# A change to a kernel

A Trainium2 kernel in raw Bass. Each change is traced through the code before it is run; then its result is given, and at the end why.

## The inputs

From the reference program:

~~~python
kernel_name = 'mk_seq_preln_d1_jaxref_r8_34f60e'
_drawn_inputs = setup_inputs
def setup_inputs(seed: int=0):
    np.random.seed(seed)
    _w = jnp.asarray
    def _L0_attn_setup():
        import jax, jax.numpy as jnp
        import numpy as np
        EPS = 1e-05
        NUM_HEADS = 16
        FEATURE_DIM = 16
        CHUNK = 64
        def _phi(x):
            f = x.shape[-1]
            return (x[..., :, None] * x[..., None, :]).reshape(*x.shape[:-1], f * f)
        key = jax.random.key(seed)
        ks = jax.random.split(key, 5)
        b, l, d = (4, 256, 128)
        h, f = (NUM_HEADS, FEATURE_DIM)
        hd = d // h
        scale = 0.02
        return {'hidden_states': jax.random.normal(ks[0], (b, l, d), jnp.float32), 'Wq': jax.random.normal(ks[1], (d, h * f), jnp.float32) * scale, 'Wk': jax.random.normal(ks[2], (d, h * f), jnp.float32) * scale, 'Wv': jax.random.normal(ks[3], (d, h * hd), jnp.float32) * scale, 'Wo': jax.random.normal(ks[4], (h * hd, d), jnp.float32) * scale}
    _L0_attn_in = _L0_attn_setup()
    def _L0_ffn_setup():
        import jax, jax.numpy as jnp
        import numpy as np
        B, S, D, E, K = (4, 256, 128, 8, 2)
        H = 4 * D
        key = jax.random.key(seed)
        ks = jax.random.split(key, 4)
        sc = lambda n: 1.0 / np.sqrt(n)
        return {'x': jax.random.normal(ks[0], (B, S, D), jnp.float32), 'gate_w': jax.random.normal(ks[1], (D, E), jnp.float32) * sc(D), 'gate_b': jnp.zeros((E,), jnp.float32), 'w1': jax.random.normal(ks[2], (E, D, H), jnp.float32) * sc(D), 'b1': jnp.zeros((E, H), jnp.float32), 'w2': jax.random.normal(ks[3], (E, H, D), jnp.float32) * sc(H), 'b2': jnp.zeros((E, D), jnp.float32)}
    _L0_ffn_in = _L0_ffn_setup()
    _d = {'L0_attn_hidden_states': _L0_attn_in['hidden_states'], 'L0_attn_Wq': _L0_attn_in['Wq'], 'L0_attn_Wk': _L0_attn_in['Wk'], 'L0_attn_Wv': _L0_attn_in['Wv'], 'L0_attn_Wo': _L0_attn_in['Wo'], 'L0_ffn_gate_w': _L0_ffn_in['gate_w'], 'L0_ffn_gate_b': _L0_ffn_in['gate_b'], 'L0_ffn_w1': _L0_ffn_in['w1'], 'L0_ffn_b1': _L0_ffn_in['b1'], 'L0_ffn_w2': _L0_ffn_in['w2'], 'L0_ffn_b2': _L0_ffn_in['b2']}
    _x0 = _d['L0_attn_hidden_states']
    _d['L0_attn_hidden_states'] = jax.random.normal(jax.random.fold_in(jax.random.key(seed), 1), (16, 256, 128), dtype=_x0.dtype)
    del _x0
    return _d
def setup_inputs(seed=0):
    import zlib
    import numpy as np
    out = dict(_drawn_inputs(seed))
    spreads = {'L0_ffn_gate_b': (0.0, 0.1), 'L0_ffn_b1': (0.0, 0.1), 'L0_ffn_b2': (0.0, 0.1)}
    factors = {}
    for name, (base, spread) in spreads.items():
        noise = np.random.default_rng([zlib.crc32(name.encode()), seed]).standard_normal(out[name].shape)
        drawn = base * np.exp(spread * noise) if base else spread * noise
        out[name] = jnp.asarray(drawn.astype(out[name].dtype))
    for name, factor in factors.items():
        out[name] = (out[name] * factor).astype(out[name].dtype)
    return out
~~~

## The kernel

This version passes the check below. Parts that the changes do not touch are left out, as marked.

~~~python
import math
import numpy as np
import concourse.bass as bass
from concourse import mybir
from contextlib import ExitStack
def after(engine, semaphore, count):
    if not (isinstance(count, int) and count <= 0):
        engine.wait_ge(semaphore, count)
def attention_moe_kernel(nc, x, Wq, Wk, Wv, Wo, gate_w, gate_b, w1, b1, w2, b2, out):
    fp32 = mybir.dt.float32
    bf16 = mybir.dt.bfloat16
    i32 = mybir.dt.int32
# ... lines 13 to 15 left out
    NB, L, D = x.shape
    P = 128
    NTK = L // P
    H, F, HD = 16, 16, 8
    E, _, FF = w1.shape
    FC = FF // P
# ... lines 22 to 26 left out
    HG = P // F
    NG = H // HG
    GROUPS = 4
    GH = H // GROUPS
    STRIP = 32
    SUB = 16
    SW = L + P
    PAIR = 2
    NP = NB // PAIR
    PT = PAIR * NTK
    DE = D + E
# ... lines 38 to 49 left out
    WIDE = WORDS * PACK
# ... lines 51 to 53 left out
    with ctx:
        def sb(name, shape, dt=fp32):
            return ctx.enter_context(nc.sbuf_tensor(name, shape, dt))
        def sem(name):
            return ctx.enter_context(nc.semaphore(name))
        wq_sb = sb("wq_sb", [P, H * F])
        wk_sb = sb("wk_sb", [P, H * F])
        wv_sb = sb("wv_sb", [P, DE])
        wo_sb = sb("wo_sb", [P, DE])
        woT = sb("woT", [P, D])
        gw_sb = sb("gw_sb", [P, E])
# ... lines 65 to 71 left out
        centre = sb("centre", [P, P])
        before = sb("before", [P, P], bf16)
        ones = sb("ones", [P, P], bf16)
        minus_half = sb("minus_half", [P, PAIR, NTK])
        parity_i = sb("parity_i", [P, 1], i32)
        parity = sb("parity", [P, 2])
        number1_i = sb("number1_i", [P, E], i32)
        number1 = sb("number1", [P, E])
        ties = sb("ties", [P, E, E])
        base = sb("base", [P, E])
        pad_rows = sb("pad_rows", [P, PADDED, ROWW])
        tile_i = sb("tile_i", [1, WIDE], i32)
        tile_no = sb("tile_no", [1, WIDE])
        tile_row = sb("tile_row", [1, WIDE])
        upto = sb("upto", [1, E, E])
# ... lines 87 to 93 left out
        xn = [sb(f"xn{i}", [P, NTK, D]) for i in range(2)]
        xnT = [sb(f"xnT{i}", [P, L]) for i in range(2)]
        q_sb = [sb(f"q_sb{i}", [P, NG * L]) for i in range(2)]
        k_sb = [[sb(f"k_sb{i}{r}", [P, NG * L]) for r in range(2)] for i in range(2)]
        v_ext = [sb(f"v_ext{i}", [P, NTK, 2, H // 2, STRIP]) for i in range(2)]
        scores = [sb(f"scores{g}", [P, GH, 3, P]) for g in range(GROUPS)]
        u_sb = sb("u_sb", [P, L // STRIP, NG, 2, SUB])
        den = sb("den", [P, NG * L // STRIP, 2])
        rden = sb("rden", [P, NG * L // STRIP, 2])
        o_sb = sb("o_sb", [P, L // STRIP, NG, 2, HD])
        oT = sb("oT", [P, L])
# ... lines 105 to 135 left out
        step_b = sb("step_b", [1, E])
        tile_row_b = sb("tile_row_b", [1, WIDE])
        xr = [sb(f"xr{i}", [P, ROWW]) for i in range(XR)]
        xw = [sb(f"xw{i}", [P, D]) for i in range(2)]
        xwT = [sb(f"xwT{i}", [P, P]) for i in range(XWT)]
        hT = [sb(f"hT{i}", [P, FF]) for i in range(2)]
        y_sb = [sb(f"y_sb{i}", [P, D]) for i in range(Y)]
        sc = ctx.enter_context(nc.psum_tensor("sc", [P, GH, 512], fp32))
# ... lines 144 to 149 stand in the diff
        wk_in = sem("wk_in")
        wq_in = sem("wq_in")
        wo_in = sem("wo_in")
        wv_in = sem("wv_in")
        gate_in = sem("gate_in")
        bias_in = sem("bias_in")
        moe_w = sem("moe_w")
        pads_in = [sem(f"pads_in{i}") for i in range(REGION // (PADDED * P) + 1)]
        pool_const = sem("pool_const")
        pool_step = sem("pool_step")
        dve_const = sem("dve_const")
        gate_step = sem("gate_step")
        gate_made = sem("gate_made")
# ... lines 163 to 170 left out
        q_done = sem("q_done")
        k_done = sem("k_done")
        half_q = sem("half_q")
        half_k = sem("half_k")
        half_q_ready = sem("half_q_ready")
        half_k_ready = [sem(f"half_k_ready{r}") for r in range(2)]
        q_ready = sem("q_ready")
        k_ready = [sem(f"k_ready{r}") for r in range(2)]
# ... lines 179 to 222 left out
        CORE, LATE, TAIL, LOGITS, CHOICE, SEND = 1, 2, 3, 4, 5, 6
# ... lines 224 to 226 left out
        def pair_of(p, lag):
            return (p - lag) // PAIR if 0 <= p - lag < NB and (p - lag) % PAIR == 0 else None
        def ln1_count(b):
            return b + 1 if b < PAIR else b // PAIR + PAIR
        def of_pair(t, k):
            return t[:, PAIR * k:PAIR * k + PAIR]
# ... lines 233 to 243 left out
            if t >= 0:
                engine.wait_ge(y_out[t % Y], 16 * (t // Y + 1))
        block = ctx.enter_context(nc.Block(no_gpsimd_drain=True))
        @block.sync
        def _(sp):
            def load_x(b):
                sp.dma_start(rows[:, b, :, 0:D], x[b].rearrange("(j p) d -> p j d", p=P)).then_inc(x_in[b], 16)
# ... lines 251 to 258 stand in the diff
            sp.dma_start(gb_sb[:, :], gate_b.partition_broadcast(P)).then_inc(bias_in, 16)
            for b in range(6, NB):
                load_x(b)
            sp.dma_start(w2_sb[:, :].rearrange("p (e c n) -> p e c n", e=E, c=FC),
                         w2.rearrange("e (c f) n -> f e c n", c=FC)).then_inc(moe_w, 16)
            sp.dma_start(b1_rows[:, :], b1.rearrange("e (c f) -> (e c) f", f=P)).then_inc(moe_w, 16)
            sp.dma_start(b2_sb[:, :], b2.rearrange("e n -> (e n)").partition_broadcast(P)).then_inc(moe_w, 16)
            sp.wait_ge(pool_const, 1)
            regions = region[0:E * REGION, :].rearrange("(e r) w -> e r w", e=E)
            for i in range(REGION // (PADDED * P)):
                lo = PADDED * P * i
                sp.dma_start(regions[:, lo:lo + PADDED * P, :].rearrange("e (p k) w -> p e (k w)", p=P),
                             pad_rows[:, :, :].rearrange("p k w -> p (k w)").unsqueeze(1)
                             .broadcast_to([P, E, PADDED * ROWW])).then_inc(pads_in[i], 16)
            sp.dma_start(region[E * REGION:E * REGION + P, :], pad_rows[:, 0, :]).then_inc(pads_in[-1], 16)
            def load_w1(t, e):
                after(sp, up_done, t - W1 + 1)
                sp.dma_start(w1_t[t % W1][:, :], w1[bass.ds(e, 1)].rearrange("e d n -> d (e n)")
                             ).then_inc(w1_in[t % W1], 16)
            def load_rows(t, row):
                written(sp, t - XR)
                sp.dma_start(xr[t % XR][:, :], region[bass.ds(row, P), :]).then_inc(xr_in[t % XR], 16)
            e = experts(sp, 0)
            row = loaded(sp, row_i[0][0:1, 0:WAVE], E * REGION)
            for t in range(4):
                load_w1(t, e[t])
            sp.wait_ge(rows_out[0], 16 * EARLY * PT)
# ... lines 286 to 291 left out
            e = e + experts(sp, 1)
            LEAD, SOME = 4, 4
            def places(t):
                t -= WAVE
                return loaded(sp, row_i[1][0:1, t:min(t + SOME, TILES - WAVE)], E * REGION)
            row = row + places(WAVE)
            for padded in pads_in:
                sp.wait_ge(padded, 16)
            sp.wait_ge(rows_out[1], 16 * (NP - EARLY) * PT)
# ... lines 301 to 303 left out
                        row = row + places(n)
                    load_rows(n, row[n])
                    if n == WAVE:
                        load_w1(t, e[t])
                if t > WAVE:
                    load_w1(t, e[t])
            for t in range(TILES - Y, TILES):
# ... lines 311 to 330 stand in the diff
                nc.scalar.activation(scores[g][:, :, :, :].rearrange("p c a t -> p c (a t)"), sc[:, :, 0:SW],
                                     ACT.Square, scale=Q_SCALE).then_inc(squared, 1)
            def exponent(k):
                act.wait_ge(shifted_ready, k + 1)
                after(act, onehot_ready, k)
                nc.scalar.activation(expo[:, :, :], shifted[:, :, :], ACT.Exp).then_inc(expo_ready, 1)
            def copy_xnT(b):
                act.wait_ge(tn_done, b + 1)
                after(act, v_done, b - 1)
                nc.scalar.copy(xnT[b % 2][:, :], p6[:, 0:L]).then_inc(xnT_ready, 1)
            def copy_q(b):
                act.wait_ge(q_done, b + 1)
                after(act, scored, GROUPS * (b - 1))
                nc.scalar.copy(q_sb[b % 2][:, :], p6[:, :]).then_inc(q_ready, 1)
            def part_k(b):
                act.wait_ge(k_done, b + 1)
                after(act, scored, GROUPS * (b - 1))
                nc.scalar.activation(k_sb[b % 2][0][:, :], p5[:, :], ACT.Copy, scale=parity[:, 0:1]).then_inc(k_ready[0], 1)
            def place_v(b):
                act.wait_ge(v_done, b + 1)
                after(act, av_done, GROUPS * (b - 1))
                for r in range(2):
                    ins = nc.scalar.copy(
                        v_ext[b % 2][:, :, r, :, SUB * r:SUB * r + HD],
                        projected[:, :, 0:D].rearrange("p j (x r d) -> p j x r d", r=2, d=HD)[:, :, :, r, :])
# ... lines 356 to 403 stand in the diff
            def copy_xwT(t):
                act.wait_ge(xwt_done, t + 1)
                after(act, up_done, t - XWT + 1)
                nc.scalar.copy(xwT[t % XWT][:, :], xw_bank[:, 0:P]).then_inc(xwT_ready, 1)
            def normalise(t):
                act.wait_ge(xr_in[t % XR], 16 * (t // XR + 1))
                after(act, xwt_done, t - 1)
                nc.scalar.activation(xw[t % 2][:, :], xr[t % XR][:, 0:D], ACT.Identity, bias=xr[t % XR][:, MEAN:MEAN + 1],
                                     scale=xr[t % XR][:, FACTOR:FACTOR + 1]).then_inc(xw_ready, 1)
            def relu_low(t, e):
                act.wait_ge(up_done, t + 1)
                after(act, down_done, t - 1)
# ... lines 416 to 420 left out
            nc.scalar.copy(b1_sb[:, :], xw_bank[:, 0:E * FC]).then_inc(b1_ready, 1)
# ... lines 422 to 439 left out
        def _(pool):
            nc.gpsimd.memset(ident[:, :], 0.0)
            nc.gpsimd.memset(before[:, :], 1.0)
            nc.gpsimd.memset(ones[:, :], 1.0)
            nc.gpsimd.memset(minus_half[:, :, :], -0.5)
            nc.gpsimd.memset(ties[:, :, :], -TINY)
            nc.gpsimd.memset(base[:, :], -float(REGION))
            nc.gpsimd.iota(parity_i[:, :], pattern=[[0, 1]], base=0, channel_multiplier=1).then_inc(pool_step, 1)
            pool.wait_ge(pool_step, 1)
            nc.gpsimd.affine_select(out=ident[:, :], in_=ident[:, :], compare_op=ALU.not_equal, fill=1.0,
                                    base=0, pattern=[[-1, P]], channel_multiplier=1).then_inc(pool_step, 1)
            nc.gpsimd.affine_select(out=before[:, :], in_=before[:, :], compare_op=ALU.is_gt, fill=0.0,
                                    base=0, pattern=[[1, P]], channel_multiplier=-1)
            nc.gpsimd.affine_select(out=ties[:, :, :], in_=ties[:, :, :], compare_op=ALU.is_gt, fill=TINY,
                                    base=0, pattern=[[1, E], [-1, E]], channel_multiplier=0)
            nc.gpsimd.iota(number1_i[:, :], pattern=[[1, E]], base=1, channel_multiplier=0)
            nc.gpsimd.iota(tile_i[:, :], pattern=[[1, WIDE]], base=0, channel_multiplier=0).then_inc(pool_step, 1)
            pool.wait_ge(pool_step, 3)
            nc.gpsimd.tensor_copy(number1[:, :], number1_i[:, :])
            nc.gpsimd.tensor_copy(tile_no[:, :], tile_i[:, :])
            def mask(b, g):
                pool.wait_ge(squared, GROUPS * b + g + 1)
                nc.gpsimd.affine_select(out=scores[g][:, :, 0:2, :], in_=scores[g][:, :, 0:2, :],
                                        compare_op=ALU.is_ge, fill=0.0, base=0,
                                        pattern=[[0, GH], [0, 2], [1, P]], channel_multiplier=-1).then_inc(masked, 1)
            def norm1_root(n, at):
                pool.wait_ge(ln1_stats, n)
                nc.gpsimd.tensor_scalar_add(ve1[:, at, :], mv1[:, at, :, 1], LN_EPS).then_inc(ln1_var, 1)
                pool.wait_ge(ln1_var, n)
                nc.gpsimd.tensor_tensor(rstd1[:, at, :], ve1[:, at, :], minus_half[:, 0:at.stop - at.start, :],
                                        ALU.pow).then_inc(ln1_rstd, 1)
            def norm2_root(k):
                pool.wait_ge(ln2_stats, PAIR * k + PAIR)
# ... lines 473 to 477 left out
            def scatter(b):
                pool.wait_ge(slots_ready, b // PAIR + 1)
                if b % PAIR == 0:
                    reach = [min(-(-PT * P * k // (PADDED * P)), REGION // (PADDED * P)) for k in (b // PAIR, b // PAIR + 1)]
                    for i in range(*reach):
                        pool.wait_ge(pads_in[i], 16)
                for j in range(NTK):
                    nc.gpsimd.indirect_dma_start(
                        out=region, out_offset=bass.IndirectOffsetOnAxis(ap=slot_i[:, b, j:j + 1], axis=0),
                        in_=rows[:, b, j, :], in_offset=None).then_inc(rows_out[b // (PAIR * EARLY)], 16)
            nc.gpsimd.memset(pad_rows[:, :, :], 0.0)
            nc.gpsimd.iota(rows[:, :, :, IDCOL].bitcast(i32), pattern=[[L, NB], [P, NTK]], base=0,
                           channel_multiplier=1).then_inc(pool_step, 1)
            pool.wait_ge(pool_step, 4)
            nc.gpsimd.memset(pad_rows[:, :, IDCOL].bitcast(i32), NOWHERE).then_inc(pool_const, 1)
            for b in range(PAIR):
                norm1_root(b + 1, slice(b, b + 1))
# ... lines 495 to 499 left out
                    in_=y_sb[t % Y][:, :], in_offset=None,
                    bounds_check=TOK - 1, oob_is_err=False).then_inc(y_out[t % Y], 16)
            for p in PERIODS:
                core, send, roots1, logits = of(p, CORE), of(p, SEND), pair_of(p, -3), pair_of(p, LOGITS)
                if p == NB:
                    scatter(send)
                if core is not None:
# ... lines 507 to 513 stand in the diff
                if logits is not None:
# ... lines 515 to 520 stand in the diff
                    mask(core, 3)
            norm2_root(NP - 1)
            scatter(NB - 4)
            scatter(NB - 3)
            for t in range(TILES):
                if t == 6:
                    scatter(NB - 2)
                    scatter(NB - 1)
                send_result(t)
        @block.vector
        def _(dve):
            def norm1_stats(batches, n):
                for b in batches:
                    dve.wait_ge(x_in[b], 16)
                    for j in range(NTK):
                        ins = nc.vector.bn_stats(stats1[:, b, j, :], rows[:, b, j, 0:D])
                ins.then_inc(ln1_step, 1)
                dve.wait_ge(ln1_step, n)
                for b in batches:
                    for j in range(NTK):
                        ins = nc.vector.bn_aggr(mv1[:, b, j, :], stats1[:, b, j, :])
                ins.then_inc(ln1_stats, 1)
            def norm1_apply(b):
                dve.wait_ge(ln1_rstd, ln1_count(b))
                after(dve, tn_done, b - 1)
                for j in range(NTK):
                    ins = nc.vector.tensor_scalar(xn[b % 2][:, j, :], rows[:, b, j, 0:D], mv1[:, b, j, 0:1],
                                                  rstd1[:, b, j:j + 1], ALU.subtract, ALU.mult)
                ins.then_inc(xn_ready, 1)
                nc.vector.tensor_tensor(std1[:, b, :], ve1[:, b, :], rstd1[:, b, :], ALU.mult)
            dve.wait_ge(pool_step, 1)
            nc.vector.tensor_single_scalar(parity_i[:, :], parity_i[:, :], F, op=ALU.bitwise_and).then_inc(dve_const, 1)
            dve.wait_ge(dve_const, 1)
            nc.vector.tensor_scalar(parity[:, 0:1], parity_i[:, :], 0.0, None, ALU.is_equal)
            nc.vector.tensor_scalar(parity[:, 1:2], parity_i[:, :], 0.0, None, ALU.is_gt)
            for k in range(PACK):
                nc.vector.memset(powers[:, k:k + 1], float(E ** k))
# ... lines 558 to 586 stand in the diff
                                        std1[:, b, :].unsqueeze(2).broadcast_to([P, NTK, E]),
                                        ALU.mult).then_inc(raw_ready, 1)
            def spread(b):
                dve.wait_ge(av_done, GROUPS * (b + 1))
                nc.vector.transpose(u_sb[:, :, :, :, :].rearrange("p n g r w -> p g n (r w)"),
                                    av[:, :].rearrange("p (g n w) -> p g n w", g=NG, w=STRIP)).then_inc(u_ready, 1)
            def divide(b):
                dve.wait_ge(u_ready, b + 1)
                heads = u_sb[:, :, :, :, :].rearrange("p n g r w -> p (n g) r w")
                nc.vector.tensor_scalar_add(den[:, :, :], heads[:, :, :, HD], ATT_EPS).then_inc(den_step, 1)
# ... lines 597 to 599 left out
                nc.vector.tensor_tensor(o_sb[:, :, :, :, :].rearrange("p n g r d -> p (n g) r d"), heads[:, :, :, 0:HD],
                                        rden[:, :, :].unsqueeze(3).broadcast_to([P, NG * L // STRIP, 2, HD]),
                                        ALU.mult).then_inc(den_step, 1)
                dve.wait_ge(den_step, 3 * b + 3)
                after(dve, wo_done, b)
                nc.vector.transpose(oT[:, :], o_sb[:, :, :, :, :].rearrange("p n g r d -> p (n g r d)")).then_inc(oT_ready, 1)
            def residual(b):
                dve.wait_ge(wo_done, b + 1)
                nc.vector.tensor_tensor(rows[:, b, :, 0:D], projected[:, :, 0:D], rows[:, b, :, 0:D], ALU.add)
                dve.wait_ge(raw_ready, b + 1)
                nc.vector.tensor_tensor(raw[:, b, :, :], projected[:, :, D:DE], raw_x[:, b, :, :],
                                        ALU.add).then_inc(x2_ready, 1)
            def norm2_stats(b):
                dve.wait_ge(x2_ready, b + 1)
                for j in range(NTK):
                    ins = nc.vector.bn_stats(stats2[:, b, j, :], rows[:, b, j, 0:D])
# ... lines 616 to 620 left out
            def wide(ap):
                return ap.unsqueeze(2).broadcast_to([P, PT, E])
            def shared(ap):
                return ap.unsqueeze(1).broadcast_to([P, PT, E])
# ... lines 625 to 627 left out
            def route_logits(k):
# ... lines 629 to 631 left out
                then(1, nc.vector.tensor_tensor(scaled[:, :, :], of_pair(raw, k).rearrange("p b j e -> p (b j) e"),
                                                wide(flat(of_pair(rstd2, k))), ALU.mult))
                then(2, nc.vector.tensor_tensor(logit[:, :, :], scaled[:, :, :], shared(gb_sb[:, :]), ALU.add))
                then(3, nc.vector.reduce_max(top[:, :], logit[:, :, :], AX.X))
                after(dve, expo_ready, k)
                nc.vector.tensor_tensor(shifted[:, :, :], logit[:, :, :], wide(top[:, :]),
                                        ALU.subtract).then_inc(shifted_ready, 1)
            def route_ahead(k):
                def then(n, ins):
                    logits_then(k, n, ins)
                then(4, nc.vector.tensor_tensor(gap[:, :, :, :], logit[:, :, :].unsqueeze(2).broadcast_to([P, PT, E, E]),
                                                logit[:, :, :].unsqueeze(3).broadcast_to([P, PT, E, E]), ALU.subtract))
                then(5, nc.vector.tensor_tensor(ahead[:, :, :, :], gap[:, :, :, :],
                                                ties[:, :, :].unsqueeze(1).broadcast_to([P, PT, E, E]), ALU.is_ge))
            def route_best(k):
# ... lines 647 to 649 left out
                then(7, nc.vector.scalar_tensor_tensor(out=best[:, :, :], in0=rank[:, :, :], scalar=1.5,
                                                       in1=shared(number1[:, :]), op0=ALU.is_lt, op1=ALU.mult))
# ... lines 652 to 688 left out
            def route_rows(k):
# ... lines 690 to 697 left out
                nc.vector.scalar_tensor_tensor(out=flat(of_pair(slot_i, k)), in0=chosen[:, :], scalar=float(REGION),
                                               in1=taken[:, 1, :], op0=ALU.mult, op1=ALU.add).then_inc(slots_ready, 1)
# ... lines 700 to 704 left out
            def table_parts(bank):
                at, parts = 0, []
# ... lines 707 to 712 left out
            def over_tiles(ap):
                return ap.unsqueeze(1).broadcast_to([1, WIDE, E])
            def whole(lacking):
                return (P - 1 if lacking else 0) / P - 0.5 + 0.5 / P
            def first_counts(parts):
                ntile, step = parts[0:2]
                dve.wait_ge(counts_read, EARLY)
                dve.wait_ge(q_ready, NB)
                tabled(nc.vector.tensor_scalar(ntile_i[:, :], base[0:1, :], 1.0 / P, REGION / P + whole(False),
                                               ALU.mult, ALU.add))
                tabled(nc.vector.tensor_copy(ntile, ntile_i[:, :]))
                nc.vector.tensor_scalar(step, ntile, -float(P), float(REGION), ALU.mult, ALU.add)
            def second_counts(parts):
                ntile, step = parts[0:2]
                dve.wait_ge(counts_read, NP)
                tabled(nc.vector.scalar_tensor_tensor(out=ntile_i[:, :], in0=base[0:1, :], scalar=1.0 / P,
                                                      in1=less[:, :], op0=ALU.mult, op1=ALU.add))
                tabled(nc.vector.tensor_copy(ntile, ntile_i[:, :]))
                nc.vector.scalar_tensor_tensor(out=step, in0=ntile, scalar=-float(P), in1=step_b[:, :],
                                               op0=ALU.mult, op1=ALU.add)
            def tiles_before(parts):
                ntile, step, cum = parts[0:3]
                tabled(nc.vector.tensor_tensor(below[:, :, :], upto[:, :, :],
                                               ntile.unsqueeze(1).broadcast_to([1, E, E]), ALU.mult))
                tabled(nc.vector.reduce_sum(cum, below[:, :, :], AX.X))
            def tiles_passed(parts):
                step, cum, tile_e, skipped = parts[1], parts[2], parts[4], parts[5]
                tabled(nc.vector.tensor_tensor(passed[:, :, :], tile_no[:, :].unsqueeze(2).broadcast_to([1, WIDE, E]),
                                               over_tiles(cum), ALU.is_ge))
                nc.vector.reduce_sum(tile_e, passed[:, :, :], AX.X)
                tabled(nc.vector.tensor_tensor(skipped, passed[:, :, :], over_tiles(step), ALU.mult))
            def tiles_packed(parts):
                tile_e, skipped, skip, weighted = parts[4:8]
                nc.vector.reduce_sum(skip, skipped, AX.X)
                tabled(nc.vector.scalar_tensor_tensor(
                    out=weighted, in0=tile_e.rearrange("p (n k) -> p n k", n=WORDS), scalar=float(E - 1),
                    in1=powers[:, :].unsqueeze(1).broadcast_to([1, WORDS, PACK]), op0=ALU.min, op1=ALU.mult))
            def table_done(parts, w, at):
                skip, weighted, packed, t_row = parts[6:10]
                nc.vector.reduce_sum(packed, weighted, AX.X)
                tabled(nc.vector.tensor_tensor(t_row, skip, at[:, :], ALU.add))
                nc.vector.tensor_scalar(row_i[w][:, :], t_row, float(E * REGION), None, ALU.min)
                nc.vector.tensor_copy(expert_i[w][:, :], packed).then_inc(table_ready[w], 1)
            def first_left(parts):
                cum, had, first_b, more = parts[2], parts[3], parts[4][:, 0:1], parts[6][:, 0:E]
                rest = REGION / P + whole(True)
                tabled(nc.vector.tensor_scalar(upto_w[:, 1:E + 1], cum, float(WAVE), None, ALU.min))
                tabled(nc.vector.scalar_tensor_tensor(out=had[:, 0:E], in0=cum, scalar=float(WAVE), in1=upto_w[:, 0:E],
                                                      op0=ALU.min, op1=ALU.subtract))
                nc.vector.memset(had[:, E:E + 1], 0.0)
                nc.vector.tensor_scalar(first_b, had[:, 0:1], float(P), None, ALU.mult)
                tabled(nc.vector.tensor_scalar(less[:, :], had[:, 0:E], -1.0, rest, ALU.mult, ALU.add))
                tabled(nc.vector.tensor_tensor(more, had[:, 1:E + 1], less[:, :], ALU.add))
                nc.vector.tensor_scalar(step_b[:, :], more, float(P), REGION - P * rest, ALU.mult, ALU.add)
                nc.vector.tensor_tensor(tile_row_b[:, :], tile_row[:, :], first_b.broadcast_to([1, WIDE]),
                                        ALU.add).then_inc(left_ready, 1)
            first, second = table_parts(p6), table_parts(p7)
            for p in PERIODS:
                if p == NB:
                    first_counts(first)
                    tiles_before(first)
                    tiles_passed(first)
                    tiles_packed(first)
                    table_done(first, 0, tile_row)
# ... lines 777 to 787 stand in the diff
                if tail is not None:
                    residual(tail)
                    norm2_stats(tail)
                if choice is not None:
                    route_sum(choice)
                    route_score(choice)
# ... lines 794 to 799 stand in the diff
                if p == NB:
                    first_left(first)
                if new is not None and new > 0:
                    part_k(new)
                    gate_x(new)
                if choice is not None:
                    route_place(choice)
                    route_taken(choice)
                    route_rows(choice)
                if logits is not None:
# ... lines 810 to 814 left out
            def relu_high(t, e):
                dve.wait_ge(up_done, t + 1)
                after(dve, down_done, t - 1)
                for c in range(FC // 2, FC):
                    at = (c - FC // 2) * P
                    ins = nc.vector.tensor_scalar(hT[t % 2][:, c * P:(c + 1) * P], up_bank[t % 2][1][:, at:at + P],
                                                  b1_sb[:, bass.ds(e * FC + c, 1)], 0.0, ALU.add, ALU.max)
                ins.then_inc(hT_high, 1)
            def begin_y(t, e):
                written(dve, t - Y)
                nc.vector.tensor_tensor(y_sb[t % Y][:, :], xr[t % XR][:, 0:D], b2_sb[:, bass.ds(e * D, D)],
                                        ALU.add).then_inc(y_begun, 1)
            def end_y(t):
                dve.wait_ge(down_done, t + 1)
                dve.wait_ge(y_begun, t + 1)
                nc.vector.tensor_tensor(y_sb[t % Y][:, :], down_bank[t % 2][:, 0:D], y_sb[t % Y][:, :],
# ... lines 831 to 882 left out
        def _(pe):
            def mm(o, l, r, start=True, stop=True):
                return nc.tensor.matmul(o, lhsT=l, rhs=r, start=start, stop=stop)
            def transpose(o, i):
                return nc.tensor.transpose(o, i, ident[:, :])
            def score_group(b, g):
                if b == 0 and g == 0:
                    pe.wait_ge(half_q_ready, 1)
                if b == 0 and g < 2:
                    pe.wait_ge(half_k_ready[g], 1)
                if g == (2 if b == 0 else 0):
                    pe.wait_ge(q_ready, b + 1)
                if b == 0 and g >= 2 or b > 0 and g < 2:
                    pe.wait_ge(k_ready[g % 2], b + 1)
                after(pe, squared, GROUPS * b + g)
                q, k, at = q_sb[b % 2], k_sb[b % 2][g % 2], (g // 2) * L
                for c in range(GH):
                    strip = slice(STRIP * c, STRIP * (c + 1))
                    mm(sc[:, c, P:SW], k[strip, at:at + P], q[strip, at:at + L])
                for c in range(GH):
                    strip = slice(STRIP * c, STRIP * (c + 1))
                    last = mm(sc[:, c, 0:P], k[strip, at + P:at + L], q[strip, at + P:at + L])
                last.then_inc(scored, 1)
            def weigh(b, g):
                gg, r = g // 2, g % 2
                pe.wait_ge(masked, GROUPS * b + g + 1)
# ... lines 909 to 916 stand in the diff
                       scores[g][:, c, 1:3, :], start=r == 0, stop=False)
                for c in range(GH):
                    last = mm(av[STRIP * c:STRIP * (c + 1), half + P:half + L], v[:, 1, r, GH * gg + c, :],
                              scores[g][:, c, 0, :], start=False, stop=r == 1)
# ... lines 921 to 927 stand in the diff
            def project_q(b):
                pe.wait_ge(xnT_ready, b + 1)
                for g in range(NG):
                    last = mm(p6[:, g * L:(g + 1) * L], wq_sb[:, g * P:(g + 1) * P], xnT[b % 2][:, :])
                last.then_inc(q_done, 1)
            def project_k(b):
                after(pe, k_ready[1], b)
# ... lines 935 to 945 stand in the diff
            def project_o(b):
                pe.wait_ge(oT_ready, b + 1)
                after(pe, x2_ready, b)
                after(pe, raw_ready, min(b + 3, NB))
                after(pe, counts_read, min((b + LATE - CHOICE) // PAIR, NP - 3) + 1)
                if b == 0:
                    pe.wait_ge(gate_made, 3)
                for j in range(NTK):
                    last = mm(projected[:, j, :], oT[:, j * P:(j + 1) * P], wo_sb[:, :])
                last.then_inc(wo_done, 1)
            def prefix(k):
                pe.wait_ge(onehot_ready, k + 1)
                pe.wait_ge(x2_ready, min(PAIR * k + CHOICE - TAIL + 1, NB) if k < NP - 2 else NB)
                mm(counted, before[:, :], onehot[:, PT:2 * PT + 1, :], stop=False)
                for n in range(1, PT + 1):
                    last = mm(counted, ones[:, :], onehot[:, PT - n:2 * PT + 1 - n, :], start=False, stop=n == PT)
# ... lines 962 to 1000 stand in the diff
                if core is None:
                    continue
                if core == 0:
                    first_period()
                    continue
                score_group(core, 0)
                if tail is not None:
                    project_o(tail)
                if new is not None and new > 0:
                    project_q(new)
                score_group(core, 1)
                if late is not None:
                    weigh(late, 2)
                    weigh(late, 3)
                score_group(core, 2)
                if new is not None and new > 0:
                    project_k(new)
                if choice is not None:
                    prefix(choice)
                if new is not None and new > 0:
                    project_v(new)
                if nxt is not None and nxt > 0:
                    transpose_xn(nxt)
                score_group(core, 3)
                weigh(core, 0)
                weigh(core, 1)
            def transpose_xw(t):
                pe.wait_ge(xw_ready, t + 1)
                after(pe, xwT_ready, t)
                transpose(xw_bank[:, 0:P], xw[t % 2][:, :]).then_inc(xwt_done, 1)
            def go_up(t):
# ... lines 1032 to 1035 left out
                after(pe, hT_low, t - 1)
                after(pe, hT_high, t - 1)
                for c in range(FC):
                    at = (c % (FC // 2)) * P
                    last = mm(up_bank[t % 2][c // (FC // 2)][:, at:at + P], w1_t[t % W1][:, c * P:(c + 1) * P],
                              xwT[t % XWT][:, :])
                last.then_inc(up_done, 1)
            def go_down(t, e):
                pe.wait_ge(hT_low, t + 1)
                pe.wait_ge(hT_high, t + 1)
                after(pe, y_ready, t - 1)
                if t == 0:
                    pe.wait_ge(u_ready, NB)
                if t == 1:
                    pe.wait_ge(k_ready[1], NB)
                for c in range(FC):
                    last = mm(down_bank[t % 2][:, 0:D], hT[t % 2][:, c * P:(c + 1) * P],
                              w2_sb[:, bass.ds(e * (FC * D) + c * D, D)], start=c == 0, stop=c == FC - 1)
                last.then_inc(down_done, 1)
# ... lines 1055 to 1097 left out
~~~

## The check

Each version is built for the chip and then run in the instruction-level simulator with its race detector on. The run must end, and the outputs must be finite and agree with the reference within bounds. A version can fail by a data race, a semaphore race, a deadlock, NaN or inf, wrong values, a read of memory that it has not written, or a refusal by the build. The simulator fills memory that was never written with NaN and refuses most reads of bytes that still belong to an earlier tile.

## Change 1, to the kernel above

~~~diff
--- before.py
+++ after.py
@@ -144,6 +144,9 @@
         av, p5, p6, p7 = [ctx.enter_context(nc.psum_tensor(n, [P, 512], fp32)) for n in ("av", "p5", "p6", "p7")]
         projected = p7[:, 0:NTK * DE].rearrange("p (j d) -> p j d", j=NTK)
         counted = p7[:, NTK * DE:NTK * DE + (PT + 1) * E]
+        first_k = [p5[:, 0:L], av[:, 0:L]]
+        first_q = [p6[:, 0:L], av[:, L:2 * L]]
+        turned, centred, gated = p7[:, 0:D], p7[:, D:DE], p7[:, DE:DE + E]
         up_bank = [[sc[:, 0, :], sc[:, 1, :]], [sc[:, 2, :], sc[:, 3, :]]]
         xw_bank = p6[:, :]
         down_bank = [av[:, :], p5[:, :]]
@@ -251,8 +254,13 @@
             load_x(0)
             sp.dma_start(gw_sb[:, :], gate_w).then_inc(gate_in, 16)
             sp.dma_start(wk_sb[:, :], Wk).then_inc(wk_in, 16)
+            sp.dma_start(wq_sb[:, :], Wq).then_inc(wq_in, 16)
             load_x(1)
-            sp.dma_start(wq_sb[:, :], Wq).then_inc(wq_in, 16)
+            by_half = Wo.rearrange("(g c x) n -> g c x n", g=NG, x=2 * HD)
+            for c in range(GH):
+                for g in range(NG):
+                    at = STRIP * c + 2 * HD * g
+                    sp.dma_start(wo_sb[at:at + 2 * HD, 0:D], by_half[g, c]).then_inc(wo_in, 16)
             sp.dma_start(wv_sb[:, 0:D], Wv).then_inc(wv_in, 16)
             for b in range(2, 6):
                 load_x(b)
@@ -311,20 +319,15 @@
                 written(sp, t)
         @block.scalar
         def _(act):
-            by_half = Wo.rearrange("(g c x) n -> g c x n", g=NG, x=2 * HD)
-            for c in range(GH):
-                for g in range(NG):
-                    at = STRIP * c + 2 * HD * g
-                    act.dma_start(wo_sb[at:at + 2 * HD, 0:D], by_half[g, c]).then_inc(wo_in, 16)
             def copy_gate():
                 act.wait_ge(gate_step, 1)
-                nc.scalar.copy(wv_sb[:, D:DE], av[:, 0:E]).then_inc(gate_made, 1)
+                nc.scalar.copy(wv_sb[:, D:DE], centred).then_inc(gate_made, 1)
             def copy_woT():
                 act.wait_ge(gate_step, 2)
-                nc.scalar.copy(woT[:, :], p7[:, 0:D]).then_inc(gate_made, 1)
+                nc.scalar.copy(woT[:, :], turned).then_inc(gate_made, 1)
             def copy_gated_output():
                 act.wait_ge(gate_step, 3)
-                nc.scalar.copy(wo_sb[:, D:DE], av[:, E:2 * E]).then_inc(gate_made, 1)
+                nc.scalar.copy(wo_sb[:, D:DE], gated).then_inc(gate_made, 1)
             def square(b, g):
                 act.wait_ge(scored, GROUPS * b + g + 1)
                 after(act, av_done, GROUPS * (b - 1) + g + 1)
@@ -356,48 +359,48 @@
                 ins.then_inc(v_ready, 1)
             def half_keys(h, done, ready):
                 act.wait_ge(done, 1)
-                nc.scalar.activation(k_sb[0][0][:, h * L:(h + 1) * L], p5[:, h * L:(h + 1) * L], ACT.Copy,
+                nc.scalar.activation(k_sb[0][0][:, h * L:(h + 1) * L], first_k[h], ACT.Copy,
                                      scale=parity[:, 0:1]).then_inc(ready, 1)
-            def half_queries(h, done, ready):
-                act.wait_ge(done, 1)
-                nc.scalar.copy(q_sb[0][:, h * L:(h + 1) * L], p6[:, h * L:(h + 1) * L]).then_inc(ready, 1)
+            copy_gate()
             copy_xnT(0)
-            copy_gate()
+            copy_woT()
             act.wait_ge(dve_const, 2)
             half_keys(0, half_k, half_k_ready[0])
-            copy_woT()
-            half_queries(0, half_q, half_q_ready)
             copy_gated_output()
-            act.wait_ge(dve_const, 5)
+            def first_period():
+                square(0, 0)
+                act.wait_ge(q_ready, 1)
+                half_keys(1, k_done, k_ready[0])
+                copy_xnT(1)
+                square(0, 1)
+                act.wait_ge(dve_const, 5)
+                place_v(0)
+                copy_q(1)
+                square(0, 2)
+                part_k(1)
+                place_v(1)
+                square(0, 3)
+                copy_xnT(2)
             for p in PERIODS:
                 new, core, nxt = of(p, 0), of(p, CORE), of(p, -1)
                 choice = pair_of(p, CHOICE)
-                if core is not None:
-                    square(core, 0)
+                if core is None:
+                    continue
+                if core == 0:
+                    first_period()
+                    continue
+                square(core, 0)
                 if choice is not None:
                     exponent(choice)
-                if core == 0:
-                    half_keys(1, k_done, k_ready[0])
-                    half_queries(1, q_done, q_ready)
-                    square(0, 1)
-                    copy_xnT(1)
-                    place_v(0)
-                    square(0, 2)
-                    copy_q(1)
-                elif core is not None:
-                    if new is not None:
-                        copy_q(new)
-                    square(core, 1)
-                    square(core, 2)
-                if new is not None and new > 0:
+                if new is not None:
+                    copy_q(new)
+                square(core, 1)
+                square(core, 2)
+                if new is not None:
                     part_k(new)
-                if new is not None and new > 1:
                     place_v(new)
-                if core is not None:
-                    square(core, 3)
-                if new == 1:
-                    place_v(1)
-                if nxt is not None and nxt > 1:
+                square(core, 3)
+                if nxt is not None:
                     copy_xnT(nxt)
                 if p == NB:
                     exponent(NP - 2)
@@ -507,7 +510,9 @@
                     mask(core, 0)
                 if p == NB:
                     scatter(send + 1)
-                if roots1 is not None and roots1 > 0:
+                if p == 1:
+                    norm1_root(ln1_count(PAIR), slice(PAIR, 2 * PAIR))
+                if roots1 is not None and roots1 > 2:
                     norm1_root(ln1_count(PAIR * roots1), slice(PAIR * roots1, PAIR * roots1 + PAIR))
                 if core is not None:
                     mask(core, 1)
@@ -515,6 +520,8 @@
                     norm2_root(logits)
                 if core is not None:
                     mask(core, 2)
+                if roots1 == 2:
+                    norm1_root(ln1_count(2 * PAIR), slice(2 * PAIR, 3 * PAIR))
                 if send is not None and p < NB:
                     scatter(send)
                 if core is not None:
@@ -558,29 +565,22 @@
             nc.vector.memset(upto_w[:, 0:1], 0.0)
             dve.wait_ge(pool_step, 2)
             nc.vector.tensor_scalar_add(centre[:, :], ident[:, :], -1.0 / D).then_inc(dve_const, 1)
-            for b in range(PAIR):
-                norm1_stats((b,), b + 1)
+            norm1_stats((0,), 1)
             norm1_apply(0)
-            dve.wait_ge(pool_step, 3)
-            nc.vector.tensor_scalar(upto[:, :, :], ties[0:1, :, :].rearrange("p a b -> p b a"), 0.0, None, ALU.is_gt)
-            nc.vector.tensor_scalar(tile_row[:, :], tile_i[:, :], float(P), None, ALU.mult)
+            norm1_stats((1,), 2)
             nc.vector.memset(v_ext[0][:, :, :, :, :], 0.0)
             nc.vector.memset(onehot[:, :, :], 0.0).then_inc(dve_const, 1)
-            nc.vector.memset(v_ext[1][:, :, :, :, :], 0.0).then_inc(dve_const, 1)
-            dve.wait_ge(dve_const, 4)
-            for i in range(2):
-                for r in range(2):
-                    last = nc.vector.memset(v_ext[i][:, :, r, :, SUB * r + HD:SUB * r + HD + 1], 1.0)
-            last.then_inc(dve_const, 1)
-            dve.wait_ge(dve_const, 5)
             def part_k(b):
                 dve.wait_ge(k_ready[0], b + 1)
                 after(dve, scored, GROUPS * (b - 1))
                 nc.vector.tensor_scalar(k_sb[b % 2][1][:, :], p5[:, :], parity[:, 1:2], None, ALU.mult).then_inc(k_ready[1], 1)
             def half_keys(h, taken, ready):
                 dve.wait_ge(taken, 1)
-                nc.vector.tensor_scalar(k_sb[0][1][:, h * L:(h + 1) * L], p5[:, h * L:(h + 1) * L], parity[:, 1:2], None,
+                nc.vector.tensor_scalar(k_sb[0][1][:, h * L:(h + 1) * L], first_k[h], parity[:, 1:2], None,
                                         ALU.mult).then_inc(ready, 1)
+            def half_queries(h, done, ready):
+                dve.wait_ge(done, 1)
+                nc.vector.tensor_copy(q_sb[0][:, h * L:(h + 1) * L], first_q[h]).then_inc(ready, 1)
             def gate_x(b):
                 dve.wait_ge(v_ready, b + 1)
                 nc.vector.tensor_tensor(raw_x[:, b, :, :], projected[:, :, D:DE],
@@ -777,11 +777,21 @@
                 new, late, tail, nxt = of(p, 0), of(p, LATE), of(p, TAIL), of(p, -1)
                 stats, logits, choice = pair_of(p, -4), pair_of(p, LOGITS), pair_of(p, CHOICE)
                 if p == 0:
+                    half_queries(0, half_q, half_q_ready)
                     half_keys(0, half_k_ready[0], half_k_ready[1])
                     norm1_apply(1)
+                    nc.vector.memset(v_ext[1][:, :, :, :, :], 0.0).then_inc(dve_const, 1)
+                    half_queries(1, q_done, q_ready)
+                    dve.wait_ge(dve_const, 4)
+                    for i in range(2):
+                        for r in range(2):
+                            last = nc.vector.memset(v_ext[i][:, :, r, :, SUB * r + HD:SUB * r + HD + 1], 1.0)
+                    last.then_inc(dve_const, 1)
+                    half_keys(1, k_ready[0], k_ready[1])
+                    dve.wait_ge(pool_step, 3)
+                    nc.vector.tensor_scalar(upto[:, :, :], ties[0:1, :, :].rearrange("p a b -> p b a"), 0.0, None, ALU.is_gt)
+                    nc.vector.tensor_scalar(tile_row[:, :], tile_i[:, :], float(P), None, ALU.mult)
                     norm1_stats((2, 3), ln1_count(2))
-                    half_keys(1, k_ready[0], k_ready[1])
-                    norm1_stats((4, 5), ln1_count(4))
                     gate_x(0)
                 if stats is not None and p > 0:
                     norm1_stats((PAIR * stats, PAIR * stats + 1), ln1_count(PAIR * stats))
@@ -794,6 +804,8 @@
                     route_onehot(choice)
                 if nxt is not None and nxt > 1:
                     norm1_apply(nxt)
+                if p == 1:
+                    norm1_stats((4, 5), ln1_count(4))
                 if late is not None:
                     spread(late)
                     divide(late)
@@ -909,8 +921,6 @@
                 if g == 0:
                     pe.wait_ge(v_ready, b + 1)
                     after(pe, u_ready, b)
-                    if b == 0:
-                        pe.wait_ge(gate_made, 3)
                 v, half = v_ext[b % 2], gg * L
                 for c in range(GH):
                     mm(av[STRIP * c:STRIP * (c + 1), half:half + L], v[:, 0, r, GH * gg + c, :],
@@ -921,7 +931,10 @@
                 last.then_inc(av_done, 1)
             def transpose_xn(b):
                 pe.wait_ge(xn_ready, b + 1)
-                after(pe, q_ready, b)
+                if b == 1:
+                    pe.wait_ge(half_q_ready, 1)
+                else:
+                    after(pe, q_ready, b)
                 for j in range(NTK):
                     last = transpose(p6[:, j * P:(j + 1) * P], xn[b % 2][:, j, :])
                 last.then_inc(tn_done, 1)
@@ -935,11 +948,14 @@
                 for g in range(NG):
                     last = mm(p5[:, g * L:(g + 1) * L], wk_sb[:, g * P:(g + 1) * P], xnT[b % 2][:, :])
                 last.then_inc(k_done, 1)
-            def project_half(bank, weight, h, done):
-                mm(bank[:, h * L:(h + 1) * L], weight[:, h * P:(h + 1) * P], xnT[0][:, :]).then_inc(done, 1)
+            def project_half(out, weight, h, done):
+                mm(out, weight[:, h * P:(h + 1) * P], xnT[0][:, :]).then_inc(done, 1)
             def project_v(b):
                 after(pe, x2_ready, b - 2)
                 after(pe, raw_ready, b)
+                if b == 0:
+                    pe.wait_ge(gate_made, 3)
+                    pe.wait_ge(wv_in, 16)
                 for j in range(NTK):
                     last = mm(projected[:, j, :], xnT[b % 2][:, j * P:(j + 1) * P], wv_sb[:, :])
                 last.then_inc(v_done, 1)
@@ -962,39 +978,45 @@
                 last.then_inc(prefix_done, 1)
             def centre_gate():
                 pe.wait_ge(gate_in, 16)
-                mm(av[:, 0:E], centre[:, :], gw_sb[:, :]).then_inc(gate_step, 1)
+                mm(centred, centre[:, :], gw_sb[:, :]).then_inc(gate_step, 1)
+            def turn_output():
                 pe.wait_ge(wo_in, GH * NG * 16)
-                transpose(p7[:, 0:D], wo_sb[:, 0:D]).then_inc(gate_step, 1)
+                pe.wait_ge(gate_made, 1)
+                transpose(turned, wo_sb[:, 0:D]).then_inc(gate_step, 1)
             def gate_output():
                 pe.wait_ge(gate_made, 2)
-                mm(av[:, E:2 * E], woT[:, :], wv_sb[:, D:DE]).then_inc(gate_step, 1)
+                mm(gated, woT[:, :], wv_sb[:, D:DE]).then_inc(gate_step, 1)
+            def stay_busy(n):
+                for _ in range(n):
+                    mm(sc[:, 0, :], ones[:, :], ones[:, :].unsqueeze(1).broadcast_to([P, 4, P]))
+            pe.wait_ge(pool_step, 1)
+            stay_busy(6)
             pe.wait_ge(dve_const, 2)
+            centre_gate()
+            stay_busy(4)
             transpose_xn(0)
-            centre_gate()
+            turn_output()
             pe.wait_ge(wk_in, 16)
             pe.wait_ge(xnT_ready, 1)
-            project_half(p5, wk_sb, 0, half_k)
+            project_half(first_k[0], wk_sb, 0, half_k)
             pe.wait_ge(wq_in, 16)
-            project_half(p6, wq_sb, 0, half_q)
+            project_half(first_q[0], wq_sb, 0, half_q)
             gate_output()
-            pe.wait_ge(half_k_ready[1], 1)
-            project_half(p5, wk_sb, 1, k_done)
             def first_period():
                 score_group(0, 0)
-                pe.wait_ge(half_q_ready, 1)
-                project_half(p6, wq_sb, 1, q_done)
-                pe.wait_ge(wv_in, 16)
+                project_half(first_q[1], wq_sb, 1, q_done)
+                project_half(first_k[1], wk_sb, 1, k_done)
+                transpose_xn(1)
                 project_v(0)
                 score_group(0, 1)
-                transpose_xn(1)
+                project_q(1)
                 score_group(0, 2)
-                project_q(1)
                 project_k(1)
+                project_v(1)
+                transpose_xn(2)
                 score_group(0, 3)
-                project_v(1)
                 weigh(0, 0)
                 weigh(0, 1)
-                transpose_xn(2)
             for p in PERIODS:
                 new, core, late, tail = of(p, 0), of(p, CORE), of(p, LATE), of(p, TAIL)
                 nxt, choice = of(p, -1), pair_of(p, CHOICE)
~~~

### Trace

1. The diff, hunk by hunk.
- PSUM aliases: `first_k` = p5[0:256], av[0:256]; `first_q` = p6[0:256], av[256:512]; `turned`, `centred`, `gated` = p7[0:128], [128:136], [136:144].
- SP: Wq moves before `load_x(1)`; the eight Wo DMAs move from ACT to SP (`wo_in`).
- ACT: the gate copies read the p7 aliases; `half_queries` leaves; new `first_period`; the `dve_const` 5 wait moves before `place_v(0)`.
- Pool: `norm1_root` for pairs 1 and 2 is repositioned.
- DVE: prologue reordered; `half_queries` added; v_ext[1], `upto`, `tile_row` move into p == 0; stats (4, 5) move to p == 1; `dve.wait_ge(dve_const, 5)` is removed.
- PE: the `gate_made` 3 wait moves from `weigh` to `project_v(0)`; `transpose_xn(1)` waits on `half_q_ready`; new `stay_busy` (reads `ones`, writes sc[:, 0, :]); prologue and `first_period` reordered.

2. `stay_busy` and `ones`. The first six matmuls follow `pe.wait_ge(pool_step, 1)`. Value 1 comes from the iota into `parity_i`, the seventh Pool instruction; `memset(ones...)` is the third and carries no increment. Does the iota's completion cover the memset? The Trainium skill, GPSIMD Engine Reference, states that an instruction completes when all eight cores have finished it, and each core takes its instructions in turn, so each core has done its share of the memset first. The passing code orders the `minus_half` memset through the same chain of `pool_step` waits. Output: 4 × 128 = 512 fp32 columns, one bank. The moving operand has a step-0 middle dim; the Trainium skill does not say whether the build accepts that, so a small doubt stays. sc bank 0 is next written by `score_group(0, 0)` on PE with `start=True`, and its first reader `square(0, 0)` waits on `scored` 1.

3. Bank p7, prologue. `centred` is written after `gate_in` and `dve_const` 2, then read by ACT at `gate_step` 1, giving `gate_made` 1. `turn_output` has `pe.wait_ge(gate_made, 1)` before writing `turned`. `copy_woT` gives 2, `gate_output` waits for 2, `copy_gated_output` gives 3, and `project_v(0)` waits for 3 and `wv_in`. The bank alternates strictly. `wo_in` reaches 8 × 16 = 128 = `GH * NG * 16`. `project_o(0)` keeps its own `gate_made` 3 wait for wo_sb[:, D:DE].

4. Bank p6. `transpose_xn(0)` writes [0:256]; `copy_xnT(0)` reads at `tn_done` 1; `project_half(first_q[0])` follows `pe.wait_ge(xnT_ready, 1)`. DVE `half_queries(0)` reads at `half_q` 1; `transpose_xn(1)` waits on `half_q_ready` 1. `project_q(1)` waits on `xnT_ready` 2. ACT `copy_q(1)` reads at `q_done` 2 (1 from the half, 2 from `project_q(1)`). `transpose_xn(2)` waits on `q_ready` 2. Every hand-over has its wait.

5. `q_ready` now has two incrementers: DVE `half_queries(1)` gives 1, ACT `copy_q(1)` gives 2. Can ACT's increment satisfy a wait for 1? ACT executes `act.wait_ge(q_ready, 1)` before it reaches `copy_q(1)`, so DVE's increment always comes first.

6. Bank av. PE writes `first_q[1]` (av[256:512], `q_done` 1) and directly after it `first_k[1]` (av[0:256], `k_done` 1):
`project_half(first_q[1], wq_sb, 1, q_done)`
`project_half(first_k[1], wk_sb, 1, k_done)`
`project_half` holds no wait. DVE `half_queries(1, q_done, q_ready)` does `dve.wait_ge(done, 1)` and copies av[256:512]. That releases the DVE read when the first matmul completes, while the second matmul is writing av[0:256] on all 128 partitions of the same 2 KiB bank. Does any other line put the DVE read after `k_done`, or the matmul after `q_ready`? DVE's earlier waits in p == 0 are `half_q`, `half_k_ready[0]`, `ln1_rstd` 2 and nothing from `tn_done` (`after` with count 0); none follows `k_done`. PE's earlier waits, in `score_group(0, 0)`, are `half_q_ready` and `half_k_ready[0]`; its first `q_ready` wait is in `score_group(0, 2)`. Neither side is ordered. The Trainium skill, PSUM — Partial Sum Buffer, states that two engines on one bank and quadrant collide even at disjoint columns, and that PSUM is to be guarded by bank. The passing version guarded each such case: `pe.wait_ge(half_k_ready[1], 1)` before the second k half and `pe.wait_ge(half_q_ready, 1)` before the second q half. A PE write and a DVE read of bank av are left unordered here.

7. The other av accesses. ACT `half_keys(1)` waits on `q_ready` 1 and `k_done` 1, so it follows DVE's read; DVE `half_keys(1)` waits on `k_ready[0]` 1. `weigh(0, 0)` follows `score_group(0, 2)` (`q_ready` 1, `k_ready[0]` 1) and `score_group(0, 3)` (`k_ready[1]` 1). These are ordered, which leaves the pair in step 6 as the one gap in this bank. Its accumulation still opens with `start=r == 0` at r = 0.

8. Bank p5. PE writes [0:256] (`half_k`); ACT reads, then DVE reads after `half_k_ready[0]`. `project_k(1)` waits on `k_ready[1]` 1, and `score_group(0, 1)` before it has waited on `half_k_ready[1]`. The removed wait guarded a p5 write that now goes to av.

9. `dve_const`. Increments: parity 1, centre 2, onehot 3, v_ext[1] 4, ones-column 5. The ones-column memsets wait for 4; `place_v(0)` follows `act.wait_ge(dve_const, 5)`, and `weigh` waits on `v_ready`, which follows it. `upto` and `tile_row` keep `pool_step` 3 and, in the printed calls, are read only at p == NB.

10. LayerNorm counts. DVE stats: 1, 2, then (2, 3) = 3 at p = 0, (4, 5) = 4 at p = 1, and `pair_of(p, -4)` at p = 2 gives pair 3 = 5. Pool: 1, 2, then 3 at p == 1, 4 after `mask(0, 2)` (`pair_of(1, -3)` = 2), 5 at p = 3. Both sides are ascending.

11. Deadlock? `transpose_xn(2)` needs `norm1_apply(2)` (`ln1_rstd` 3), which needs Pool after `mask(0, 0)` and DVE after `gate_x(0)` (`v_ready` 1, from `place_v(0)` after `project_v(0)`); all precede it. `project_v(1)` needs `raw_ready` 1 from `gate_x(0)` at p = 0. `project_k(1)` needs DVE `half_keys(1)` at p = 0. Pool root 4 needs stats (4, 5), issued right after `norm1_apply(2)`, which depend only on `x_in`. ACT `place_v(1)` (`v_done` 2) precedes `square(0, 3)`, as PE's `project_v(1)` precedes `score_group(0, 3)`. DVE `part_k(1)` needs `k_ready[0]` 2 from ACT after `project_k(1)`. No cycle forms.

12. Weighing. Semaphore counts, p5, p6, p7 and the order of waits close. The step-0 operand in `stay_busy` is a minor doubt about the build, and the read of `ones` rests on Pool's in-order completion. The unordered pair in step 6 is present on every schedule: the matmul into av[0:256] against DVE's copy from av[256:512], released by the matmul just before it. The forecast is a data race in the form of a PSUM bank conflict on av, in the first period.

Verdict before the run: it fails with a data race (chance of passing: 20 in 100).

### Result

The version failed with a data race.

~~~text
PsumBankConflict: PSUM bank conflict (core 0): DVE READ(av) and the earlier PE WRITE(av) both use PSUM bank 4, partitions 0-31, and nothing orders them: the earlier instruction is PE instruction #27 and engine DVE is only synchronized with PE instructions through #26.
Prior Instruction I-5090 :  PE Matmult out=[dt.float32@av_set:[[512, 128], [1, 256]]] in=[dt.float32@xnT0_set:[[256, 128], [1, 256]], dt.float32@wk_sb_set+128:[[256, 128], [1, 128]]] start_tensor_calc=True stop_tensor_calc=True tile_size=(128, 128) tile_position=(0, 0)  update:S[k_done]++1
Current Instruction I-2790 : DVE TensorCopy wait:S[q_done]>=1 out=[dt.float32@q_sb0_set+256:[[512, 128], [1, 256]]] in=[dt.float32@av_set+256:[[512, 128], [1, 256]]]  update:S[q_ready]++1
~~~

## Trying a fix

Step 6 found this fault: PE instruction #27 is `project_half(first_k[1], wk_sb, 1, k_done)`, and the DVE copy holds only `q_done` 1, set by #26. DVE's av read must wait for `k_done` 1. Since PE issues the key half last, that one wait covers both writes and keeps PE's order.

~~~diff
--- before.py
+++ after.py
@@ -782,5 +782,5 @@
                     norm1_apply(1)
                     nc.vector.memset(v_ext[1][:, :, :, :, :], 0.0).then_inc(dve_const, 1)
-                    half_queries(1, q_done, q_ready)
+                    half_queries(1, k_done, q_ready)
                     dve.wait_ge(dve_const, 4)
                     for i in range(2):
~~~

Matmuls complete in program order, so `k_done` 1 means both halves in av are written. ACT and DVE then read in turn, and `weigh(0, 0)` follows both. PE reaches the key half without needing this copy, so no cycle appears. `q_done` 2 still releases `copy_q(1)`, and the second `k_done` increment follows `k_ready[1]` 1. A later fault hidden by the early stop, or one in left-out lines, is the remaining risk. Chance of passing: 88 in 100.

The patched version passed the check.

The run confirms that nothing else fails the check once DVE's copy waits for `k_done` 1; the patched version was not run on a chip. The patch cures the fault: the bank read now follows both PE writes. It gives up only the overlap of that copy with the key-half matmul. A wait on `q_ready` 1 before the key half on PE is another place to mend, which no run tested.

## Why change 1 failed

The deciding rule is the one step 6 cites from the PSUM page: two engines on one bank and quadrant collide even at disjoint columns. In the kernel before the change the k halves lay in p5 and the q halves in p6, so these two accesses were in different banks.

On a chip. The failing version would be harmed when the two overlap: by the PSUM page, a collision error is raised and the colliding read mostly returns wrong data, here into `q_sb[0]` (not run on a chip).

The trace in hindsight. Step 6 decided it and named the pair that the message reports.

The doubts of steps 2 and 12 are settled for the build and the simulator: the patched version keeps `stay_busy` unchanged, so the step-0 moving operand is accepted and the read of `ones` behind `pool_step` 1 raises no race; this says nothing about the chip. The same pass agrees with step 7's "one gap in this bank" and step 11's absence of a cycle. Steps 10 and 11 rested on `of` and `PERIODS`, whose definitions are left out, and did not say so. Step 9's "read only at p == NB" is shown only for the printed calls: `tiles_before` reads `upto`, and the calls on `second` are left out.

To carry over. When a change places two matmul outputs in disjoint columns of one PSUM bank, check every read by another engine against every matmul into the same bank and quadrant, not only against the one that wrote the columns it reads. Each such pair must be ordered one way or the other: the read waits for the matmul, or the matmul waits for the read.
